# A change to a kernel

A Trainium2 kernel in Tile for eight cores. Each change is traced through the code before it is run; then its result is given, and at the end why.

## The inputs

From the reference program:

~~~python
kernel_name = 'mk_vit_tower_d2_tok_img512_r4_e273f9'
~~~

The reference program's inputs, by name, type and shape, before any split over the cores:

~~~text
x: bfloat16 [128, 2, 104, 104]
L0_tok_gamma: bfloat16 [10, 104, 104]
L0_tok_beta: bfloat16 [10, 104, 104]
L0_tok_W: bfloat16 [128, 10, 8, 8]
L0_tok_b: bfloat16 [128]
L0_attn_positions: bfloat16 [256, 128]
L0_attn_scales: bfloat16 [256]
L0_attn_values: bfloat16 [256, 128]
L0_attn_W_out: bfloat16 [128, 128]
L0_attn_b_out: bfloat16 [128]
L0_ffn_weight: bfloat16 [128, 128]
L1_ffn_router_w: bfloat16 [64, 128]
L1_ffn_bias: bfloat16 [64]
L1_ffn_shared_w_gate: bfloat16 [2, 64, 128]
L1_ffn_shared_w_up: bfloat16 [2, 64, 128]
L1_ffn_shared_w_down: bfloat16 [2, 128, 64]
L1_ffn_w_gate: bfloat16 [64, 64, 128]
L1_ffn_w_up: bfloat16 [64, 64, 128]
L1_ffn_w_down: bfloat16 [64, 128, 64]
~~~

## The kernel

This version passes the check below. Parts that the changes do not touch are left out, as marked.

~~~python
import numpy as np
import concourse.bass as bass
from concourse import mybir
FP = mybir.dt.float32
BF = mybir.dt.bfloat16
HF = mybir.dt.float16
FR = mybir.dt.float32r
AL = mybir.AluOpType
AF = mybir.ActivationFunctionType
AX = mybir.AxisListType
NB = 16
NP = 169
T = NB * NP
U = 338
NU = T // U
TT = 114
TO = (0, 112, 224)
E = 64
CAP = 4056.0
GRP = [list(range(8))]
# ... lines 21 to 24 left out
def kernel(tc, ins, outs):
    nc = tc.nc
    out = outs[0]
    V, S, G, PE, SY = nc.vector, nc.scalar, nc.gpsimd, nc.tensor, nc.sync
    outf = out[:, :, :].rearrange("b t d -> (b t) d")
    mask_np = np.zeros((80, 13, 104), np.float32)
    for s in range(5):
        for dy in range(8):
            m = np.ones((13, 104), np.float32)
# ... lines 34 to 41 left out
            for cc in range(2):
                mask_np[s * 16 + cc * 8 + dy] = m
    ind_np = np.zeros((128, 3, 16), np.float32)
    for p in range(128):
        b, q = p // 8, p % 4
        ind_np[p, 0, b] = 1
        ind_np[p, 1, b] = float(q == 0)
        ind_np[p, 2, b] = float(q == 3)
    utr_np = (np.arange(338)[None, :] >= np.arange(TT)[:, None]).astype(np.float32)
    tri_np = np.zeros((8, 64, 8), np.float32)
    for k in range(8):
        tri_np[k, :, :k] = 1
    vv = np.ones(128) / np.sqrt(128.0)
    cen = np.eye(128) - np.outer(vv, vv)
    w_ = vv.copy()
    w_[127] -= 1.0
    rot = (np.eye(128) - 2.0 * np.outer(w_, w_) / (w_ @ w_)) @ cen
    rot[127, :] = 0
    rot_d = nc.inline_tensor(np.ascontiguousarray(rot.T).astype(np.float32), name="rot_d")
    row_np = np.zeros((1, 512), np.float32)
# ... lines 62 to 65 left out
    ident_d = nc.inline_tensor(np.eye(128, dtype=np.float32), name="ident_d")
    mask_d = nc.inline_tensor(mask_np.reshape(80, 1352).astype(mybir.dt.np(BF)), name="mask_d")
    ind_d = nc.inline_tensor(ind_np.reshape(128, 48), name="ind_d")
    utr_d = nc.inline_tensor(utr_np.astype(mybir.dt.np(BF)), name="utr_d")
    tri_d = nc.inline_tensor(tri_np, name="tri_d")
    scr = nc.dram_tensor("scr", (8, LP), BF)
    gbs = nc.dram_tensor("gbs", (2, 8, 13520), BF)
    gates_d = nc.dram_tensor("gates_d", (E, T), BF)
    SC = float(1.0 / np.sqrt(512.0))
    x = ins["x"]
    with tc.sbuf_pool(name="cst", bufs=1) as C:
        man = {mybir.EngineType.PE, mybir.EngineType.Activation, mybir.EngineType.DVE, mybir.EngineType.Pool}
        pro = tc.manual_schedule()
        pro.__enter__()
        S.preload_act_table_set("natural_log_exp_and_others")
        zt = C.tile([8, GU], BF, name="zt")
        V.memset(zt[:], 0.0)
        SY.dma_start(out=scr[:, GU:LP - GU].rearrange("d (r x) -> d r x", x=104),
                     in_=x[:, :, :, :].rearrange("b c (py dy) x -> dy (b c py) x", dy=8))
        identf = C.tile([128, 128], FP, name="identf")
        identb = C.tile([128, 128], BF, name="identb")
        identh = C.tile([128, 128], HF, name="identh")
        cmat = C.tile([128, 128], FR, name="cmat")
        S.dma_start(out=scr[:, 0:GU], in_=zt[:])
        S.dma_start(out=scr[:, LP - GU:], in_=zt[:])
        for k, nm_ in enumerate(("L0_tok_gamma", "L0_tok_beta")):
            G.dma_start(out=gbs[k].rearrange("d (r x) -> d r x", x=104), in_=ins[nm_][:, :, :].rearrange("c (py dy) x -> dy (c py) x", dy=8))
        G.dma_start(out=identf[:], in_=ident_d[:, :])
        onesm = C.tile([128, 128], BF, name="onesm")
        V.memset(onesm[:], 1.0 / 128)
        onesf = C.tile([128, 128], FP, name="onesf")
# ... lines 97 to 106 stand in the diff
        V.memset(e7[:], 1e-7)
        VW = C.tile([128, 2, 128], HF, name="VW")
        VWc = C.tile([128, 2, 128], HF, name="VWc")
# ... lines 110 to 116 stand in the diff
        WD = C.tile([128, 33, 128], BF, name="WD")
        h = C.tile([128, T], FR, name="h")
        hf = h[:].bitcast(FP)
        x2 = C.tile([128, T], FP, name="x2")
        x4 = C.tile([128, T], HF, name="x4")
        triT = C.tile([64, 8], FP, name="triT")
# ... lines 123 to 130 stand in the diff
            return PS.tile([128, 512], FP, name=n, tag="b", bufs=4)
        def ppc(n):
            return PS.tile([128, 512], FP, name=n, tag="pc", bufs=3)
        def schedule(gens, order):
# ... lines 135 to 151 stand in the diff
            yield
            pv = PS.tile([128, 512], FP, name="pv", tag="v", bufs=1)
            rs_ = W.tile([128, U], FP, name="rs_")
            PE.matmul(pv[:, 0:n], onesm[:], sq[:, 0:n], start=True, stop=True)
# ... lines 156 to 162 stand in the diff
        wap = tc.sbuf_pool(name="wa", bufs=3)
        WA = wap.__enter__()
        cvp = tc.sbuf_pool(name="cv", bufs=1)
        P = cvp.__enter__()
        xs2 = NT.tile([128, 2, 26, 104], BF, name="xs2", tag="nat")
        SY.dma_start(out=xs2[:, 0], in_=x[:, :, :, :].rearrange("b c (q y) x -> (b c q) y x", q=4))
        wn = P.tile([128, 640], BF, name="wn")
        G.dma_start(out=wn[:], in_=ins["L0_tok_W"][:, :, :, :].rearrange("e c a b -> e (c a b)"))
        mk = P.tile([80, 1352], BF, name="mk")
        G.dma_start(out=mk[:], in_=mask_d[:, :])
        ind = P.tile([128, 3, 16], FP, name="ind")
        S.dma_start(out=ind[:], in_=ind_d[:, :].rearrange("p (a b) -> p a b", a=3))
        bcol = P.tile([128, 1], BF, name="bcol")
        G.dma_start(out=bcol[:], in_=ins["L0_tok_b"][:].rearrange("(p o) -> p o", o=1))
        cmr = P.tile([128, 128], FR, name="cmr")
        cmr32 = P.tile([128, 128], FP, name="cmr32")
        G.dma_start(out=cmr32[:], in_=rot_d[:, :])
        row = P.tile([1, 512], FP, name="row")
        G.dma_start(out=row[:], in_=row_d[:, :])
        gam = P.tile([80, 1352], BF, name="gam")
        bet = P.tile([80, 1352], BF, name="bet")
        for k, t_ in enumerate((gam, bet)):
            G.dma_start(out=t_[:], in_=bass.AP(tensor=gbs[:, :, :].tensor, offset=k * 108160, ap=[[1352, 10], [13520, 8], [1, 1352]]))
        xgb = [P.tile([128, 2, 1352], HF, name=f"xgb{i}") for i in range(4)]
        x1b = [P.tile([128, U], HF, name=f"x1b{i}") for i in range(3)]
        wT = P.tile([128, 8, 128], BF, name="wT")
        V.memset(wT[:], 0.0)
# ... lines 190 to 193 left out
        V.tensor_copy(identb[:], identf[:])
        V.tensor_copy(identh[:], identf[:])
        V.tensor_copy(cmr[:], cmr32[:])
        V.tensor_scalar(out=cmat[:], in0=identf[:], scalar1=-1.0 / 128, scalar2=None, op0=AL.add)
        wnv = wn[:].rearrange("e (k dx) -> e k dx", dx=8)
        pw = PS.tile([128, 1024], BF, name="pw", tag="b", bufs=4)
        for dx in range(8):
            PE.transpose(pw[0:80, dx * 128:dx * 128 + 128], wnv[:, :, dx], identb[:])
# ... lines 202 to 210 left out
        SY.dma_start(out=sc1[:], in_=ins["L0_attn_scales"][:].rearrange("(o d) -> o d", o=1).to_broadcast([128, 256]))
        xt = P.tile([80, NB, 1352], BF, name="xt")
        sv = scr[:, :]
        def load_xt(b0, nb):
            for s, (ysh, xsh) in enumerate(((0, 0), (4, -4), (4, 4), (-4, -4), (-4, 4))):
                for cc in range(2):
                    for dyd, nd in (((0, 8),) if s == 0 else ((0, 4), (4, 4))):
                        ysrc = dyd + ysh
                        base = GU + (ysrc // 8) * 104 + xsh + cc * 1352 + b0 * 2704
                        a = bass.AP(tensor=sv.tensor, offset=(ysrc % 8) * LP + base, ap=[[LP, nd], [2704, nb], [1, 1352]])
                        p0 = s * 16 + cc * 8 + dyd
# ... lines 222 to 225 left out
        SY.dma_start(out=triT[:], in_=tri_d[bass.ds(pid, 1), :, :].rearrange("o p f -> (o p) f"))
        SY.dma_start(out=utr[:], in_=utr_d[:, :])
# ... lines 228 to 232 left out
        SY.dma_start(out=rbb[:], in_=ins["L1_ffn_bias"][:].rearrange("(o d) -> o d", o=1).to_broadcast([128, 64]))
        st = P.tile([128, 2, 9], FP, name="st")
        xjunk = NT.tile([128, 26, 104], BF, name="xjunk", tag="nat")
        S.activation(xs2[:, 1], xs2[:, 0], AF.Square, accum_out=st[:, 1, 0:1])
        S.activation(xjunk[:], xs2[:, 0], AF.Copy, accum_out=st[:, 0, 0:1])
        S.copy(wT[0:80].rearrange("p a b -> p (a b)"), pw[0:80, :])
        pt = PS.tile([128, 1024], BF, name="ptw", tag="b", bufs=4)
        for a in range(2):
            PE.transpose(pt[:, a * 128:a * 128 + 128], pn[:, a, :], identb[:])
            PE.transpose(pt[:, 256 + a * 128:384 + a * 128], vn[:, a, :], identb[:])
        PE.transpose(pt[:, 512:640], won[:], identb[:])
        posT = P.tile([128, 256], HF, name="posT")
        onesq = P.tile([128, 256], HF, name="onesq")
        p32 = P.tile([128, 256], FP, name="p32")
        S.activation(p32[:], pt[:, 0:256], AF.Copy, scale=-2.0)
        vT_ = P.tile([128, 384], BF, name="vT_")
        S.copy(vT_[:], pt[:, 256:640])
        p2 = P.tile([128, 256], FP, name="p2")
        G.tensor_tensor(out=p2[:], in0=p32[:], in1=p32[:], op=AL.mult)
        pq = pmid("pq")
        PE.matmul(pq[:, 0:256], cmr32[:], p32[:], start=True, stop=False)
        pp = ppc("pp")
        PE.matmul(pp[0:1, 0:256], onesf[:, 0:1], p2[:], start=True, stop=True)
        prow = P.tile([1, 256], FP, name="prow")
        S.activation(prow[:], pp[0:1, 0:256], AF.Copy, scale=0.25)
        hi = P.tile([1, 256], HF, name="hi")
        S.copy(hi[:], prow[:])
        lo = P.tile([1, 256], FP, name="lo")
        G.tensor_tensor(out=lo[:], in0=prow[:], in1=hi[:], op=AL.subtract)
        PE.matmul(pq[:, 0:256], row[:, 0:128], prow[:], start=False, stop=True)
        def red(i, ysl, xsl):
            V.tensor_reduce(out=st[:, :, i:i + 1], in_=xs2[:, :, ysl, xsl], axis=AX.XY, op=AL.add)
        a4, z4, al = slice(0, 4), slice(100, 104), slice(0, 104)
        y0, y1, ya = slice(0, 4), slice(22, 26), slice(0, 26)
        mid = slice(4, 100)
# ... lines 268 to 279 left out
        V.tensor_tensor(out=st2[:, :, 0:1], in0=s_(1), in1=s_(2), op=AL.add)
        V.tensor_scalar(out=st2[:, :, 1:2], in0=s_(0), scalar1=5.0, scalar2=None, op0=AL.mult)
        V.scalar_tensor_tensor(out=st2[:, :, 0:1], in0=st2[:, :, 0:1], scalar=-2.0, in1=st2[:, :, 1:2], op0=AL.mult, op1=AL.add)
        V.tensor_tensor(out=s_(5), in0=s_(5), in1=s_(6), op=AL.add)
        V.scalar_tensor_tensor(out=st2[:, :, 1:2], in0=s_(3), scalar=-2.0, in1=s_(5), op0=AL.mult, op1=AL.subtract)
        V.tensor_tensor(out=s_(7), in0=s_(7), in1=s_(8), op=AL.add)
        V.scalar_tensor_tensor(out=st2[:, :, 2:3], in0=s_(4), scalar=-2.0, in1=s_(7), op0=AL.mult, op1=AL.subtract)
        for k in range(2):
            V.tensor_scalar(out=rs[:, k, :], in0=ind[:, 0, :], scalar1=st2[:, k, 0:1], scalar2=None, op0=AL.mult)
            V.scalar_tensor_tensor(out=rs[:, k, :], in0=ind[:, 1, :], scalar=st2[:, k, 1:2], in1=rs[:, k, :], op0=AL.mult, op1=AL.add)
            V.scalar_tensor_tensor(out=rs[:, k, :], in0=ind[:, 2, :], scalar=st2[:, k, 2:3], in1=rs[:, k, :], op0=AL.mult, op1=AL.add)
        gm = mk
        V.tensor_tensor(out=gm[:], in0=gam[:], in1=mk[:], op=AL.mult)
        pst = pmid("pst")
        PE.matmul(pst[:, 0:32], onesf[:], rs[:].rearrange("p a b -> p (a b)"), start=True, stop=True)
        mom = P.tile([128, 2, 16], FP, name="mom")
        V.tensor_scalar(out=mom[:].rearrange("p a b -> p (a b)"), in0=pst[:, 0:32], scalar1=1.0 / 108160, scalar2=None, op0=AL.mult)
        nm = P.tile([128, 16], FP, name="nm")
        rst = P.tile([128, 16], FP, name="rst")
        S.copy(posT[:], pq[:, 0:256])
        V.tensor_scalar(out=nm[:], in0=mom[:, 0, :], scalar1=-1.0, scalar2=None, op0=AL.mult)
        V.tensor_tensor(out=rst[:], in0=nm[:], in1=nm[:], op=AL.mult)
        V.tensor_tensor(out=rst[:], in0=mom[:, 1, :], in1=rst[:], op=AL.subtract)
        S.activation(rst[:], rst[:], AF.Ln, bias=e7[:])
        S.activation(rst[:], rst[:], AF.Exp, scale=-0.5)
# ... lines 305 to 308 left out
        pgb = pmid("pgb")
        for dx in range(8):
            PE.matmul(pgb[:, 0:169], wT[0:80, dx, :], gv[:, :, dx::8], start=dx == 0, stop=dx == 7)
        pgb2 = pmid("pgb2")
        for dx in range(8):
            PE.matmul(pgb2[:, 0:169], wT[0:80, dx, :], bv[:, :, dx::8], start=dx == 0, stop=dx == 7)
        def mul_image(b, e_, k=None):
            c = slice(0, 1352) if k is None else slice(k * 676, k * 676 + 676)
            e_.tensor_tensor(out=xgb[b // 2 % 4][0:80, b % 2, c], in0=xt[:, b, c], in1=gm[:, c], op=AL.mult)
        nmr = P.tile([128, 16], FP, name="nmr")
        V.tensor_tensor(out=nmr[:], in0=nm[:], in1=rst[:], op=AL.mult)
        for b, e_ in ((0, V), (1, V), (2, V), (3, G)):
# ... lines 321 to 324 left out
        V.tensor_scalar(out=Wb[:], in0=pgb2[:, 0:169], scalar1=bf32[:, 0:1], scalar2=None, op0=AL.add)
        pro.__exit__(None, None, None)
        def prep():
            yield
            pq2 = pmid("pq2")
# ... lines 330 to 332 left out
            S.copy(onesq[:], pq2[:, 0:256])
            for a in range(2):
                yield
                pv = pmid("pvw")
                PE.matmul(pv[:, 0:128], vT_[:, a * 128:a * 128 + 128], vT_[:, 256:384], start=True, stop=False)
                PE.matmul(pv[:, 0:128], onesm1[:], bo[:], start=False, stop=True)
                yield
                S.copy(VW[:, a, :], pv[:, 0:128])
                yield
                vmean = P.tile([128, 1], FP, name=f"vmean{a}")
                V.tensor_reduce(out=vmean[:], in_=VW[:, a, :], axis=AX.X, op=AL.add)
                V.tensor_scalar(out=vmean[:], in0=vmean[:], scalar1=-1.0 / 128, scalar2=None, op0=AL.mult)
                V.tensor_scalar(out=VWc[:, a, :], in0=VW[:, a, :], scalar1=vmean[:, 0:1], scalar2=None, op0=AL.add)
            yield
            S.copy(scl[:], sc1[:])
            S.copy(rb[:], rbb[:])
        def prep_ffn():
            yield
            wam = P.tile([128, 1], FP, name="wam")
            V.tensor_reduce(out=wam[:], in_=wf[:], axis=AX.X, op=AL.max, apply_absolute_value=True)
            yield
            pa = pmid("pa2")
            PE.transpose(pa[0:1, 0:128], wam[:], identf[:])
            yield
            am1 = P.tile([1, 1], FP, name="am1")
            V.tensor_reduce(out=am1[:], in_=pa[0:1, 0:128], axis=AX.X, op=AL.max)
            V.tensor_scalar(out=am1[:], in0=am1[:], scalar1=1e-12, scalar2=None, op0=AL.max)
            yield
            pb = pmid("pb2")
# ... lines 362 to 365 left out
            V.reciprocal(wsr[:, 1:2], wsr[:, 0:1])
# ... lines 367 to 372 left out
            pr = PS.tile([128, 1024], BF, name="pr", tag="b", bufs=4)
            PE.transpose(pr[:, 0:64], rwn[:], identb[0:64, 0:64])
            yield
            V.tensor_copy(rwT[:], pr[:, 0:64])
        offs = {}
        def pool_images():
            for u in range(NU):
# ... lines 380 to 383 left out
                for k in range(2):
                    b = u * 2 + k
                    G.tensor_scalar(out=off[:, k * 169:k * 169 + 169], in0=Wg[:], scalar1=nmr[:, b:b + 1], scalar2=1.0, op0=AL.mult, op1=AL.mult)
                G.tensor_tensor(out=off[:].rearrange("p (k n) -> p k n", k=2), in0=off[:].rearrange("p (k n) -> p k n", k=2), in1=Wb[:, None, :].to_broadcast([128, 2, 169]), op=AL.add)
                offs[u] = off
                if u >= 2 and u % 2 == 0:
                    for k in range(2):
                        yield
                        mul_image(2 * u + 1, G, k)
        def phase_a(u):
            sl = slice(u * U, (u + 1) * U)
# ... lines 395 to 400 left out
            pcv = pmid("pcv")
# ... lines 402 to 404 left out
            for k in range(2):
                b = u * 2 + k
                V.scalar_tensor_tensor(out=h[:, b * 169:b * 169 + 169], in0=pcv[:, k * 169:k * 169 + 169], scalar=rst[:, b:b + 1], in1=offs[u][:, k * 169:k * 169 + 169], op0=AL.mult, op1=AL.add)
            pc, rs_ = yield from layernorm(sl, U, cmr)
            yield
            x1 = x1b[u % 3]
            V.tensor_tensor(out=x1[0:127], in0=pc[0:127, 0:U], in1=rs_[0:127], op=AL.mult)
            yield
            x1q = WA.tile([128, U], HF, name="x1q")
            G.tensor_tensor(out=x1q[:], in0=x1[:], in1=x1[:], op=AL.mult)
            yield
            pds = [pmid("pd0"), pmid("pd1")]
            dd = WA.tile([TT, 768], FP, name="dd", bufs=4)
            for k in range(3):
                o = pds[k // 2][0:TT, (k % 2) * 256:(k % 2) * 256 + 256]
                PE.matmul(o, x1[:, TO[k]:TO[k] + TT], posT[:], start=True, stop=False)
                PE.matmul(o, x1q[:, TO[k]:TO[k] + TT], onesq[:], start=False, stop=True)
            yield
            V.tensor_scalar(out=dd[:, 0:512], in0=pds[0][0:TT, :], scalar1=1e-18, scalar2=None, op0=AL.max)
            V.tensor_scalar(out=dd[:, 512:768], in0=pds[1][0:TT, 0:256], scalar1=1e-18, scalar2=None, op0=AL.max)
# ... lines 425 to 427 left out
            S.activation(dd[:], dd[:], AF.Exp, scale=0.5)
            yield
            S.activation(dd[:], dd[:], AF.Ln, bias=c01[0:TT])
            yield
            S.activation(dd[:], dd[:], AF.Exp, scale=-1.0)
            yield
            mx = WA.tile([TT, 3], FP, name="mx")
            sm = WA.tile([TT, 3], FP, name="sm")
            for k in range(3):
                ks = slice(k * 256, k * 256 + 256)
                V.tensor_tensor_reduce(out=dd[:, ks], in0=dd[:, ks], in1=scl[0:TT], scale=1.0, scalar=-3.0e38, op0=AL.mult, op1=AL.max, accum_out=mx[:, k:k + 1])
# ... lines 439 to 441 left out
            ee = WA.tile([TT, 768], HF, name="ee")
            for k in range(3):
                ks = slice(k * 256, k * 256 + 256)
                S.activation(ee[:, ks], dd[:, ks], AF.Exp, bias=mx[:, k:k + 1], accum_out=sm[:, k:k + 1])
            yield
            V.reciprocal(sm[:], sm[:])
            yield
            for k in range(3):
                ks = slice(k * 256, k * 256 + 256)
                G.tensor_scalar(out=ee[:, ks], in0=ee[:, ks], scalar1=sm[:, k:k + 1], scalar2=1.0, op0=AL.mult, op1=AL.mult)
            yield
            aT = WA.tile([128, 2, U], HF, name="aT")
            pt = PS.tile([128, 2, 512], HF, name="pt2", tag="b", bufs=4)
            for k in range(3):
                for a in range(2):
                    PE.transpose(pt[:, a, TO[k]:TO[k] + TT], ee[:, k * 256 + a * 128:k * 256 + a * 128 + 128], identh[0:TT, 0:TT])
            yield
            pc = ppc("pc")
            PE.matmul(pc[:, 0:U], cmat[:], h[:, sl], start=True, stop=False)
            yield
            V.tensor_copy(aT[:], pt[:, :, 0:U])
            yield
            for a in range(2):
                PE.matmul(pc[:, 0:U], VWc[:, a, :], aT[:, a, :], start=False, stop=a == 1)
            po = pmid("po0")
            for a in range(2):
                PE.matmul(po[:, 0:U], VW[:, a, :], aT[:, a, :], start=a == 0, stop=a == 1)
            yield
            V.tensor_tensor(out=h[:, sl], in0=hf[:, sl], in1=po[:, 0:U], op=AL.add)
            rs_ = yield from variance(pc, U, True)
            yield
            V.tensor_tensor(out=x2[:, sl], in0=pc[:, 0:U], in1=rs_[:], op=AL.mult)
            yield
            V.tensor_reduce(out=am[:, u:u + 1], in_=x2[:, sl], axis=AX.X, op=AL.max, apply_absolute_value=True)
        wts = (("L1_ffn_w_gate", "L1_ffn_shared_w_gate", WG), ("L1_ffn_w_up", "L1_ffn_shared_w_up", WU), ("L1_ffn_w_down", "L1_ffn_shared_w_down", WD))
        nats = {}
        def load_weights(k):
            nm_, sh_, W_ = wts[k]
            nat = NT.tile([128, 33, 128], BF, name="nat", tag="nat")
            if W_ is WD:
# ... lines 482 to 487 left out
        def background():
            for k in range(3):
                W_ = wts[k][2]
                for j0 in range(0, 33, 8):
# ... lines 492 to 494 left out
                    pt = PS.tile([128, 1024], BF, name="pte", tag="b", bufs=4)
                    for j in range(n):
                        PE.transpose(pt[:, j * 128:j * 128 + 128], nat[:, j0 + j, :], identb[:])
                    ev = (k * 5 + j0 // 8) % 2
                    yield
                    if j0 == 32 and W_ is WD:
                        (V.tensor_scalar_mul if ev else S.mul)(W_[:, 32, :], pt[:, 0:128], 0.5)
                    else:
                        (V.tensor_copy if ev else S.copy)(W_[:, j0:j0 + n, :].rearrange("p a b -> p (a b)"), pt[:, 0:n * 128])
        load_weights(0)
        load_weights(1)
        with tc.manual_schedule(engines=man):
            schedule([phase_a(u) for u in range(2)] + [prep()] + [phase_a(u) for u in range(2, NU)] + [pool_images(), prep_ffn()],
# ... lines 508 to 511 left out
            V.tensor_reduce(out=ax1[:], in_=am[:], axis=AX.X, op=AL.max)
            ev = P.tile([128, 8, 1], FP, name="ev")
            with tc.collective(replica_groups=GRP, shared_outs=[ev[:]], sems=1) as cc:
                (recv,) = cc.sems
                cc.remote_dma_broadcast_einops(ev[:], ax1[:], remote_sem=recv, repeat="R p f -> S p R f")
                cc.wait_inc(recv, 16, acquire=[ev[:]])
            bg = background()
            for _ in range(12):
                next(bg)
            load_weights(2)
            for _ in range(2):
                next(bg)
            amc = P.tile([128, 1], FP, name="amc")
            V.tensor_reduce(out=amc[:], in_=ev[:].rearrange("p a b -> p (a b)"), axis=AX.X, op=AL.max)
            pa = pmid("pa3")
            PE.transpose(pa[0:1, 0:128], amc[:], identf[:])
            g1 = P.tile([1, 1], FP, name="g1")
            V.tensor_reduce(out=g1[:], in_=pa[0:1, 0:128], axis=AX.X, op=AL.max)
            V.tensor_scalar(out=g1[:], in0=g1[:], scalar1=1e-12, scalar2=None, op0=AL.max)
            pb = pmid("pb3")
            PE.matmul(pb[:, 0:1], onesf[0:1, :], g1[:], start=True, stop=True)
            V.tensor_copy(ga[:, 0:1], pb[:, 0:1])
            V.reciprocal(ga[:, 1:2], ga[:, 0:1])
            V.tensor_scalar(out=ga[:, 2:3], in0=ga[:, 1:2], scalar1=448.0, scalar2=None, op0=AL.mult)
            V.tensor_scalar(out=ga[:, 3:4], in0=ga[:, 0:1], scalar1=wcs[:, 0:1], scalar2=1.0 / 448.0, op0=AL.mult, op1=AL.mult)
        cvp.__exit__(None, None, None)
        wap.__exit__(None, None, None)
        rtp = tc.sbuf_pool(name="rt", bufs=1, reuse_waits="tile")
# ... lines 540 to 546 stand in the diff
            hs = h[:, sl]
            hsf = hf[:, sl]
            yield
            xs = WB.tile([128, U], FP, name="xs")
            V.tensor_scalar(out=xs[:], in0=x2[:, sl], scalar1=ga[:, 2:3], scalar2=None, op0=AL.mult)
            xq = WB.tile([128, U], BF, name="xq")
            q_ = e4m3(nc, WB, xq[:], xs, [128, U], "x")
            for d_ in (0.42, 0.42, 0.25):
                yield
                next(q_)
            yield
            po = pmid("pof")
# ... lines 559 to 638 stand in the diff
            yield
# ... lines 640 to 708 stand in the diff
            chunks.append((c0, n))
            c0 += n
        def gates(c):
# ... lines 712 to 726 stand in the diff
            pos = {}
            todo = []
            def load_gates(c, q):
                c0, n = chunks[c]
                gb8 = P.tile([128, 4, 512], BF, name="gb", bufs=8)
                j = order[q]
                for e in range(2):
                    SY.dma_start(out=gb8[e * 64:e * 64 + 64, :, 0:n], in_=bass.AP(tensor=gd.tensor, offset=(2 * j + e) * T + c0, ap=[[0, 64], [2 * T, 4], [1, n]]))
                gbt[c, j // 4] = gb8
            def up(i):
# ... lines 737 to 744 stand in the diff
                S.activation(sg[:, 0:n], ph[:, 0:n], AF.Silu)
                if i % 4 == 1:
                    us = P.tile([128, 512], BF, name="us")
                    S.copy(us[:, 0:n], pu[:, 0:n])
                    st_[i] = (sg, us, n)
                else:
                    st_[i] = (sg, pu, n)
            def mul(i):
                sg, u_, n = st_[i]
                hu = P.tile([128, 512], BF, name="hu", bufs=LAG + 5)
                V.tensor_tensor(out=hu[:, 0:n], in0=sg[:, 0:n], in1=u_[:, 0:n], op=AL.mult)
                st_[i] = hu
            def gate(i):
                c, q = items[i]
                n = chunks[c][1]
                j = order[q]
                hu = st_[i]
                if j < 32:
                    gb = gbt[c, j // 4][:, j % 4, :]
                    hg = P.tile([128, 512], BF, name="hg", bufs=6)
                    (G if i % 2 else V).tensor_tensor(out=hg[:, 0:n], in0=hu[:, 0:n], in1=gb[:, 0:n], op=AL.mult)
                    st_[i] = hg
            def down(i, slot):
# ... lines 768 to 774 stand in the diff
                    return
                m = n // 4
                fT = P.tile([128, 512], BF, name="fT", bufs=2)
                V.tensor_tensor(out=fT[:, 0:n], in0=hf[:, c0:c0 + n], in1=po[:, 0:n], op=AL.add)
# ... lines 779 to 788 stand in the diff
                        cc.remote_dma_broadcast_einops(ev[:], mine[:], remote_sem=recv, repeat="R p f -> S p R f")
                        cc.wait_inc(recv, 16, acquire=[ev[:]])
                def tail3():
                    ov = outf.rearrange("(r t) d -> r t d", r=8)[:, c0:c0 + n, :].rearrange("r (p k) d -> p r (k d)", k=4)
                    SY.dma_start(out=ov, in_=ev[:])
# ... lines 794 to 802 stand in the diff
                        load_gates(*loads[nl])
                        nl += 1
                    if i < NI:
                        up(i)
                    tgt = min(i - 2, NI - 1) if i >= NI else min(i - 2, int((i - LAG) * 1.2))
                    if 0 <= i - 1 < NI:
                        mul(i - 1)
                    k = 0
                    while gt <= tgt and (gt == 0 or k < 3):
                        gate(gt)
                        gt += 1
                        k += 1
                    while dn < gt - 2 or (i >= NI and dn < gt):
                        down(dn, i)
                        dn += 1
                    for e in [e for e in todo if e[0] <= i]:
                        e[1]()
                        todo.remove(e)
# ... lines 821 to 826 stand in the diff
    for _ in e4m3(nc, P, dst, xs, shape, tag):
        pass
def e4m3(nc, P, dst, xs, shape, tag):
    V = nc.vector
    K = float(2 ** 20 + 1)
    Mg = float(1.5 * 2 ** 14)
    d = P.tile(shape, FP, name="qd" + tag)
    V.scalar_tensor_tensor(out=d[:], in0=xs[:], scalar=K, in1=xs[:], op0=AL.mult, op1=AL.subtract)
    yield
    V.scalar_tensor_tensor(out=d[:], in0=xs[:], scalar=K, in1=d[:], op0=AL.mult, op1=AL.subtract)
    yield
    V.tensor_scalar(out=dst, in0=d[:], scalar1=Mg, scalar2=Mg, op0=AL.add, op1=AL.subtract)
    yield
~~~

## The check

Each version is built for the chip and then run in the instruction-level simulator with its race detector on. The run must end, and the outputs must be finite and agree with the reference within bounds. A version can fail by a data race, a semaphore race, a deadlock, NaN or inf, wrong values, a read of memory that it has not written, or a refusal by the build. The simulator fills memory that was never written with NaN and refuses most reads of bytes that still belong to an earlier tile. Tile gives a tile its slot at its first write; tiles of one tag take their slots in the order in which the code first writes them, while other ready work may be reordered; a deadlock over slots is found when the kernel is built.

## Change 1, to the kernel above

~~~diff
--- before.py
+++ after.py
@@ -97,10 +97,10 @@
         V.memset(onesf[:], 1.0)
         onesm1 = C.tile([1, 128], BF, name="onesm1")
         V.memset(onesm1[:], 1.0)
-        zrow = C.tile([1, U], BF, name="zrow")
-        V.memset(zrow[:], 0.0)
         eps5 = C.tile([128, 1], FP, name="eps5")
         V.memset(eps5[:], 1e-5)
+        lsc = C.tile([128, 1], FP, name="lsc")
+        V.memset(lsc[:], float(0.5 * np.log(SC)))
         c01 = C.tile([128, 1], FP, name="c01")
         V.memset(c01[:], 0.1)
         e7 = C.tile([128, 1], FP, name="e7")
@@ -110,7 +110,7 @@
         scl = C.tile([128, 256], FP, name="scl")
         wq = C.tile([128, 128], BF, name="wq")
         wcs = C.tile([128, 1], FP, name="wcs")
-        rwT = C.tile([128, 64], FP, name="rwT")
+        rwT = C.tile([128, 64], BF, name="rwT")
         rb = C.tile([128, 64], FP, name="rb")
         WG = C.tile([128, 33, 128], BF, name="WG")
         WU = C.tile([128, 33, 128], BF, name="WU")
@@ -123,8 +123,6 @@
         am = C.tile([128, NU], FP, name="am")
         ga = C.tile([128, 4], FP, name="ga")
         utr = C.tile([TT, 338], BF, name="utr")
-        onesw = C.tile([TT, 338], BF, name="onesw")
-        V.memset(onesw[:], 1.0)
         psum = tc.psum_pool(name="ps", bufs=2)
         PS = psum.__enter__()
         def pmid(n):
@@ -135,17 +133,17 @@
             for g_ in gens:
                 next(g_)
             for d in order:
-                next(gens[int(d, 16)], None)
+                next(gens[int(d, 36)], None)
             assert all(next(g_, None) is None for g_ in gens)
         work = tc.sbuf_pool(name="wk", bufs=4)
         W = work.__enter__()
-        def layernorm(sl, n, cm):
+        def layernorm(sl, n, cm, bias=0.0):
             yield
             pc = ppc("pc")
             PE.matmul(pc[:, 0:n], cm[:], h[:, sl], start=True, stop=True)
-            rs_ = yield from variance(pc, n)
+            rs_ = yield from variance(pc, n, bias=bias)
             return pc, rs_
-        def variance(pc, n, par=False):
+        def variance(pc, n, par=False, bias=0.0):
             yield
             sq = W.tile([128, U], HF, name="sq")
             S.activation(sq[:, 0:n], pc[:, 0:n], AF.Square)
@@ -156,7 +154,7 @@
             yield
             S.activation(rs_[:, 0:n], pv[:, 0:n], AF.Ln, bias=eps5[:])
             yield
-            S.activation(rs_[:, 0:n], rs_[:, 0:n], AF.Exp, scale=-0.5)
+            S.activation(rs_[:, 0:n], rs_[:, 0:n], AF.Exp, scale=-0.5, bias=bias)
             return rs_
         natp = tc.sbuf_pool(name="nt", bufs=2, side="right")
         NT = natp.__enter__()
@@ -540,7 +538,7 @@
         R = rtp.__enter__()
         wbp = tc.sbuf_pool(name="wb", bufs=3, reuse_waits="tile")
         WB = wbp.__enter__()
-        vT = R.tile([64, T], FP, name="vT")
+        vT = R.tile([64, T], BF, name="vT")
         rk = R.tile([64, T], FP, name="rk")
         def phase_b(u):
             sl = slice(u * U, (u + 1) * U)
@@ -559,80 +557,35 @@
             PE.matmul(po[:, 0:U], wq[:], xq[:], start=True, stop=True)
             yield
             V.scalar_tensor_tensor(out=hs, in0=po[:, 0:U], scalar=ga[:, 3:4], in1=hsf, op0=AL.mult, op1=AL.add)
-            pc, rs_ = yield from layernorm(sl, U, cmat)
-            yield
-            x3 = WB.tile([128, U + 4], HF, name="x3")
+            pc, rs_ = yield from layernorm(sl, U, cmat, lsc[:])
+            yield
+            x3 = x3s[u]
             G.memset(x3[:, U:U + 4], 0.0)
             V.tensor_tensor(out=x3[:, 0:U], in0=pc[:, 0:U], in1=rs_[:], op=AL.mult)
             yield
-            en = WB.tile([86, 4, 170], HF, name="en", bufs=4)
-            xtk = WB.tile([86, 4, 128], HF, name="xtk", bufs=6)
-            pss = [pmid("ps0"), pmid("ps1")]
-            nm2 = WB.tile([86, 4], FP, name="nm2", bufs=4)
+            pc = ppc("pc")
             for b in range(2):
-                for k in range(2):
-                    o = b * 169 + k * 86
-                    PE.matmul(pss[b][0:86, k * 169:k * 169 + 169], x3[:, o:o + 86], x3[:, b * 169:b * 169 + 169], start=True, stop=True, skip_group_check=True)
-            ptk = PS.tile([128, 1024], HF, name="ptk", tag="b", bufs=4)
+                PE.matmul(pc[:, b * 169:b * 169 + 169], cmat[:], h[:, u * U + b * 169:u * U + b * 169 + 169], start=b == 0, stop=False, skip_group_check=True)
             for b in range(2):
-                for k in range(2):
-                    PE.transpose(ptk[0:86, (b * 2 + k) * 128:(b * 2 + k) * 128 + 128], x3[:, b * 169 + k * 86:b * 169 + k * 86 + 86], identh[:])
-            yield
-            for b in range(2):
-                V.tensor_reduce(out=nm2[:, b * 2:b * 2 + 2], in_=pss[b][0:86, 0:338].rearrange("p (k n) -> p k n", k=2), axis=AX.X, op=AL.max, negate=True)
-            yield
-            V.tensor_scalar(out=nm2[:], in0=nm2[:], scalar1=SC, scalar2=None, op0=AL.mult)
-            yield
-            rsum = WB.tile([86, 4], FP, name="rsum", bufs=4)
-            for b in range(2):
-                for k in range(2):
-                    i = b * 2 + k
-                    S.activation(en[:, i, 0:169], pss[b][0:86, k * 169:k * 169 + 169], AF.Exp, scale=SC, bias=nm2[:, i:i + 1], accum_out=rsum[:, i:i + 1])
-            yield
-            S.copy(xtk[:].rearrange("p a b -> p (a b)"), ptk[0:86, 0:512])
-            yield
-            V.reciprocal(rsum[:], rsum[:])
-            yield
-            for i in range(2):
-                G.tensor_scalar(out=en[:, i, 0:169], in0=en[:, i, 0:169], scalar1=rsum[:, i:i + 1], scalar2=1.0, op0=AL.mult, op1=AL.mult)
-            yield
-            for i in range(2, 4):
-                V.tensor_scalar(out=en[:, i, 0:169], in0=en[:, i, 0:169], scalar1=rsum[:, i:i + 1], scalar2=None, op0=AL.mult)
-            yield
-            et = WB.tile([86, 2, 340], HF, name="et")
-            pet = PS.tile([128, 2, 512], HF, name="pet", tag="b", bufs=4)
-            for b in range(2):
-                for k, nn in ((0, 86), (1, 83)):
-                    for r, mn in ((0, 86), (1, 83)):
-                        PE.transpose(pet[0:mn, r, b * 170 + k * 86:b * 170 + k * 86 + nn], en[0:nn, b * 2 + k, r * 86:r * 86 + mn], identh[0:nn, 0:nn])
-            yield
-            pc = ppc("pc")
-            PE.matmul(pc[:, 0:U], cmat[:], hs, start=True, stop=False)
-            yield
-            for r, mn in ((0, 86), (1, 83)):
-                S.copy(et[0:mn, r, :].rearrange("p (b n) -> p b n", b=2)[:, :, 0:169], pet[0:mn, r, 0:340].rearrange("p (b n) -> p b n", b=2)[:, :, 0:169])
-            yield
-            for dst, st0 in ((pc, False), (None, True)):
-                if dst is None:
-                    dst = po = pmid("po1")
-                for b in range(2):
-                    for r, mn in ((0, 86), (1, 83)):
-                        PE.matmul(dst[:, b * 169:b * 169 + 169], xtk[0:mn, b * 2 + r, :], et[0:mn, r, b * 170:b * 170 + 169], start=st0 and r == 0, stop=st0 and r == 1, skip_group_check=True)
-                if not st0:
-                    PE.matmul(pc[:, 0:U], onesm1[:], zrow[:], start=False, stop=True)
-            yield
-            V.tensor_tensor(out=hs, in0=hsf, in1=po[:, 0:U], op=AL.add)
-            rs_ = yield from variance(pc, U, True)
+                if b:
+                    yield
+                for r in range(2):
+                    PE.matmul(pc[:, b * 169:b * 169 + 169], xtks[u][:, b, r, :], ets[u][:, b, r, 0:169], start=False, stop=r == 1, skip_group_check=True)
+            rs_ = yield from variance(pc, U)
             yield
             x4f = WB.tile([128, U], FP, name="x4f")
             V.tensor_tensor(out=x4f[:], in0=pc[:, 0:U], in1=rs_[:], op=AL.mult)
+            yield
+            G.tensor_copy(x4[:, sl], x4f[:])
+            yield
+            xlo = WB.tile([128, U], HF, name="xlo")
+            G.tensor_tensor(out=xlo[:], in0=x4f[:], in1=x4[:, sl], op=AL.subtract)
             yield
             pl = pmid("pl")
             lgt = WB.tile([TT, 3, 64], FP, name="lgt")
             for k in range(3):
-                PE.matmul(pl[0:TT, k * 64:k * 64 + 64], x4f[:, TO[k]:TO[k] + TT], rwT[:], start=True, stop=True)
-            yield
-            G.tensor_copy(x4[:, sl], x4f[:])
+                PE.matmul(pl[0:TT, k * 64:k * 64 + 64], x4[:, u * U + TO[k]:u * U + TO[k] + TT], rwT[:], start=True, stop=False)
+                PE.matmul(pl[0:TT, k * 64:k * 64 + 64], xlo[:, TO[k]:TO[k] + TT], rwT[:], start=False, stop=True)
             yield
             m8 = WB.tile([TT, 3, 8], FP, name="m8", bufs=4)
             V.tensor_tensor(out=lgt[:], in0=pl[0:TT, 0:192].rearrange("p (a b) -> p a b", a=3), in1=rb[0:TT, None, :].to_broadcast([TT, 3, 64]), op=AL.add)
@@ -640,69 +593,113 @@
             for k in range(3):
                 V.max(m8[:, k, :], lgt[:, k, :])
             msk = WB.tile([TT, 3, 64], BF, name="msk", bufs=5)
-            eg = WB.tile([TT, 3, 64], FP, name="eg", bufs=4)
-            nmx = WB.tile([TT, 3], FP, name="nmx", bufs=4)
-            zz = WB.tile([TT, 3], FP, name="zz", bufs=4)
-            s6 = WB.tile([TT, 3], FP, name="s6", bufs=4)
-            e6 = WB.tile([TT, 3, 6], FP, name="e6", bufs=4)
-            yield
-            V.tensor_scalar(out=nmx[:].rearrange("p (a b) -> p a b", b=1), in0=m8[:, :, 0:1], scalar1=-1.0, scalar2=None, op0=AL.mult)
-            V.tensor_tensor(out=e6[:], in0=m8[:, :, 0:6], in1=m8[:, :, 0:1].to_broadcast([TT, 3, 6]), op=AL.subtract)
-            yield
-            S.activation(e6[:], e6[:], AF.Exp)
-            for k in range(3):
-                S.activation(eg[:, k], lgt[:, k], AF.Exp, bias=nmx[:, k:k + 1], accum_out=zz[:, k:k + 1])
+            eg = WB.tile([TT, 6, 64], FP, name="eg", bufs=4)
+            gn = WB.tile([TT, 3, 64], BF, name="gn", bufs=4)
+            s6 = WB.tile([TT, 6], FP, name="s6", bufs=4)
+            yield
+            G.tensor_tensor(out=eg[:, 3:6], in0=lgt[:], in1=m8[:, :, 0:1].to_broadcast([TT, 3, 64]), op=AL.subtract)
             yield
             V.tensor_tensor(out=msk[:], in0=lgt[:], in1=m8[:, :, 5:6].to_broadcast([TT, 3, 64]), op=AL.is_ge)
             yield
-            V.tensor_reduce(out=s6[:], in_=e6[:], axis=AX.X, op=AL.add)
-            yield
-            V.scalar_tensor_tensor(out=s6[:], in0=zz[:], scalar=1e-9, in1=s6[:], op0=AL.mult, op1=AL.add)
-            yield
-            V.reciprocal(s6[:], s6[:])
-            yield
-            for k in range(3):
-                V.scalar_tensor_tensor(out=eg[:, k], in0=eg[:, k], scalar=s6[:, k:k + 1], in1=msk[:, k], op0=AL.mult, op1=AL.mult)
-            mc, mc2 = mcs[u], mcs[u + 1]
-            yield
-            G.tensor_tensor(out=mc2[:], in0=mc[:], in1=msk[:, 2], op=AL.add)
-            for k in range(2):
-                G.tensor_tensor(out=mc2[0:112, :], in0=mc2[0:112, :], in1=msk[0:112, k], op=AL.add)
-            yield
-            pt = pmid("plT")
-            for k in range(3):
-                PE.transpose(pt[0:64, TO[k]:TO[k] + TT], eg[:, k], identf[0:TT, 0:TT])
-            yield
-            S.copy(vT[:, sl], pt[0:64, 0:U])
-            yield
             prk = pmid("prk")
-            PE.matmul(prk[0:64, 0:U], mc[:], onesw[:, 0:U], start=True, stop=False)
-            PE.matmul(prk[0:64, 0:U], msk[0:112, 0], utr[0:112, 0:U], start=False, stop=False)
+            PE.matmul(prk[0:64, 0:U], msk[0:112, 0], utr[0:112, 0:U], start=True, stop=False)
             PE.matmul(prk[0:64, 112:U], msk[0:112, 1], utr[0:112, 0:U - 112], start=False, stop=False)
             PE.matmul(prk[0:64, 224:U], msk[:, 2], utr[:, 0:U - 224], start=False, stop=True)
             yield
-            S.copy(rk[:, sl], prk[0:64, 0:U])
-        mcs = [WB.tile([TT, 64], BF, name=f"mc{u}", bufs=1) for u in range(NU + 1)]
-        V.memset(mcs[0][:], 0.0)
+            S.activation(eg[:, 0:3], eg[:, 3:6], AF.Exp)
+            nexp.append(u)
+            if len(nexp) == NU:
+                S.preload_act_table_set("silu_and_others")
+            yield
+            G.tensor_tensor(out=eg[:, 3:6], in0=eg[:, 0:3], in1=msk[:], op=AL.mult)
+            yield
+            if u:
+                S.activation(rk[:, sl], prk[0:64, 0:U], AF.Identity, bias=rk[:, u * U - 1:u * U])
+            else:
+                S.copy(rk[:, sl], prk[0:64, 0:U])
+            yield
+            V.tensor_reduce(out=s6[:], in_=eg[:], axis=AX.X, op=AL.add)
+            yield
+            V.scalar_tensor_tensor(out=s6[:, 3:6], in0=s6[:, 0:3], scalar=1e-9, in1=s6[:, 3:6], op0=AL.mult, op1=AL.add)
+            yield
+            V.reciprocal(s6[:, 3:6], s6[:, 3:6])
+            yield
+            G.tensor_tensor(out=gn[:], in0=eg[:, 3:6], in1=s6[:, 3:6].rearrange("p (a b) -> p a b", b=1).to_broadcast([TT, 3, 64]), op=AL.mult)
+            yield
+            pt = PS.tile([128, 1024], BF, name="plT", tag="b", bufs=4)
+            for k in range(3):
+                PE.transpose(pt[0:64, TO[k]:TO[k] + TT], gn[:, k], identb[0:TT, 0:TT])
+            yield
+            S.copy(vT[:, sl], pt[0:64, 0:U])
+        nexp = []
+        x3s = [WB.tile([128, U + 4], HF, name="x3", bufs=NU) for u in range(NU)]
+        ens = [WB.tile([86, 2, 2, 172], HF, name="en", bufs=NU) for u in range(NU)]
+        xtks = [WB.tile([86, 2, 2, 128], HF, name="xtk", bufs=NU) for u in range(NU)]
+        ets = [WB.tile([86, 2, 2, 170], HF, name="et", bufs=NU) for u in range(NU)]
+        def image(u, b):
+            x3, en, xtk, et = x3s[u], ens[u][:, b], xtks[u][:, b], ets[u][:, b]
+            yield
+            pss = pmid("ps0")
+            for k in range(2):
+                o = b * 169 + k * 86
+                PE.matmul(pss[0:86, k * 169:k * 169 + 169], x3[:, o:o + 86], x3[:, b * 169:b * 169 + 169], start=True, stop=True, skip_group_check=True)
+            yield
+            nm2 = WB.tile([86, 2], FP, name="nm2", bufs=6)
+            V.tensor_reduce(out=nm2[:], in_=pss[0:86, 0:338].rearrange("p (k n) -> p k n", k=2), axis=AX.X, op=AL.max, negate=True)
+            yield
+            rsum = WB.tile([86, 2], FP, name="rsum", bufs=6)
+            for k in range(2):
+                S.activation(en[:, k, 0:169], pss[0:86, k * 169:k * 169 + 169], AF.Exp, bias=nm2[:, k:k + 1], accum_out=rsum[:, k:k + 1])
+            yield
+            V.reciprocal(rsum[:], rsum[:])
+            yield
+            G.memset(en[:, :, 169:172], 0.0)
+            for k in range(2):
+                G.tensor_scalar(out=en[:, k, 0:169], in0=en[:, k, 0:169], scalar1=rsum[:, k:k + 1], scalar2=1.0, op0=AL.mult, op1=AL.mult)
+            yield
+            ptk = PS.tile([128, 1024], HF, name="ptk", tag="b", bufs=4)
+            for k in range(2):
+                PE.transpose(ptk[0:86, k * 128:k * 128 + 128], x3[:, b * 169 + k * 86:b * 169 + k * 86 + 86], identh[:])
+            yield
+            pet = PS.tile([128, 1024], HF, name="pet", tag="b", bufs=4)
+            for k, nn in ((0, 86), (1, 83)):
+                for r in range(2):
+                    PE.transpose(pet[0:86, r * 512 + k * 86:r * 512 + k * 86 + nn], en[0:nn, k, r * 86:r * 86 + 86], identh[0:nn, 0:nn])
+            yield
+            S.activation(xtk.rearrange("p a b -> p (a b)"), ptk[0:86, 0:256], AF.Copy, scale=float(SC ** -0.5))
+            yield
+            S.copy(et[:, :, 0:169], pet[0:86, :].rearrange("p (r n) -> p r n", r=2)[:, :, 0:169])
+            if b:
+                yield
+                po = pmid("po1")
+                for b_ in range(2):
+                    for r in range(2):
+                        PE.matmul(po[:, b_ * 169:b_ * 169 + 169], xtks[u][:, b_, r, :], ets[u][:, b_, r, 0:169], start=r == 0, stop=r == 1, skip_group_check=True)
+                yield
+                sl = slice(u * U, (u + 1) * U)
+                V.tensor_tensor(out=h[:, sl], in0=hf[:, sl], in1=po[:, 0:U], op=AL.add)
         with tc.manual_schedule(engines=man):
-            schedule([phase_b(u) for u in range(NU)] + [bg],
-                ('0001010101021021020132103221102310243130224033204554002413054013430141506466315713015821464725522547'
-                 '7228352250333501033611630024300462246146117687414665414852151527700235503387051870615002163276233763'
-                 '2104130460642206564321103524533724121274477351311727654705746653882262828054483684730483548076178586'
-                 '716554333724355671622475641624744356567463537657765355744674567677665577675776667777'))
+            schedule([phase_b(u) for u in range(NU)] + [image(u, b) for u in range(NU) for b in range(2)] + [bg],
+                ('01o0102001231213402032405011034051214251o215230826938249385697886o739894o369735783891a9b28ac9bdac4db'
+                 '5a6ac3be6bde0fccefaadfdbe0afbebdafbcddccfd9c4ff75497fo4oeeeo0e5454gohg6h05go5hijgig1j6gih1hojhigigjb'
+                 'j1hhbgiiijihjjjo06o6o0610671k0l7ok012lk7d1lk2dkkl32l7lf7k1f32kll17kmnlm43nhm4hn0mmm0n2nn4m0m321nn00n'
+                 '2oo51mjj232534523406134l21406l3576n524n7506732563567153767260450331176450576411435364422634452211755'
+                 '0326761424367607550213407713664577246617725362574375773454675676'))
         cnt = R.tile([128, 1], FP, name="cnt")
-        V.memset(cnt[:], 0.0)
-        V.tensor_copy(cnt[0:64, :], rk[:, T - 1:T])
         ev2 = R.tile([128, 8, 1], FP, name="ev2")
-        with tc.collective(replica_groups=GRP, shared_outs=[ev2[:]], sems=1) as cc:
-            (recv,) = cc.sems
-            cc.remote_dma_broadcast_einops(ev2[:], cnt[:], remote_sem=recv, repeat="R p f -> S p R f")
-            cc.wait_inc(recv, 16, acquire=[ev2[:]])
         pre = R.tile([64, 8], FP, name="pre")
         thr = R.tile([64, 1], FP, name="thr")
-        V.tensor_tensor(out=pre[:], in0=ev2[0:64].rearrange("p a b -> p (a b)"), in1=triT[:], op=AL.mult)
-        V.tensor_reduce(out=thr[:], in_=pre[:], axis=AX.X, op=AL.add)
-        V.tensor_scalar(out=thr[:], in0=thr[:], scalar1=-1.0, scalar2=CAP, op0=AL.mult, op1=AL.add)
+        def counts():
+            V.memset(cnt[:], 0.0)
+            V.tensor_copy(cnt[0:64, :], rk[:, T - 1:T])
+            with tc.collective(replica_groups=GRP, shared_outs=[ev2[:]], sems=1) as cc:
+                (recv,) = cc.sems
+                cc.remote_dma_broadcast_einops(ev2[:], cnt[:], remote_sem=recv, repeat="R p f -> S p R f")
+                cc.wait_inc(recv, 16, acquire=[ev2[:]])
+        def thresholds():
+            V.tensor_tensor(out=pre[:], in0=ev2[0:64].rearrange("p a b -> p (a b)"), in1=triT[:], op=AL.mult)
+            V.tensor_reduce(out=thr[:], in_=pre[:], axis=AX.X, op=AL.add)
+            V.tensor_scalar(out=thr[:], in0=thr[:], scalar1=-1.0, scalar2=CAP, op0=AL.mult, op1=AL.add)
         gT = R.tile([64, T], BF, name="gT")
         chunks, c0 = [], 0
         for n in (400, 512, 512, 512, 512, 256):
@@ -712,15 +709,14 @@
             c0, n = chunks[c]
             V.scalar_tensor_tensor(out=gT[:, c0:c0 + n], in0=rk[:, c0:c0 + n], scalar=thr[:, 0:1], in1=vT[:, c0:c0 + n], op0=AL.is_le, op1=AL.mult)
             SY.dma_start(out=gates_d[:, c0:c0 + n], in_=gT[:, c0:c0 + n])
-        gates(0)
         wbp.__exit__(None, None, None)
         natp.__exit__(None, None, None)
-        psum.__exit__(None, None, None)
         order = [32] + list(range(32))
         items = [(c, q) for c in range(len(chunks)) for q in range(33)]
         NI = len(items)
-        LAG = 12
-        with tc.sbuf_pool(name="ew", bufs=4, reuse_waits="tile") as P, tc.psum_pool(name="ep", bufs=2, reuse_waits="tile") as PS:
+        LAG = 22
+        FIRST = 9
+        with tc.sbuf_pool(name="ew", bufs=4, reuse_waits="tile") as P:
             gd = gates_d[:, :]
             st_ = {}
             gbt = {}
@@ -737,8 +733,8 @@
                 c, q = items[i]
                 c0, n = chunks[c]
                 j = order[q]
-                ph = PS.tile([128, 512], FP, name="ph", bufs=3)
-                pu = PS.tile([128, 512], FP, name="pu", bufs=3)
+                ph = ppc("ph")
+                pu = pmid("pu")
                 PE.matmul(ph[:, 0:n], WG[:, j, :], x4[:, c0:c0 + n], start=True, stop=True)
                 PE.matmul(pu[:, 0:n], WU[:, j, :], x4[:, c0:c0 + n], start=True, stop=True)
                 sg = P.tile([128, 512], BF, name="sg")
@@ -768,7 +764,7 @@
                 c, q = items[i]
                 c0, n = chunks[c]
                 if q == 0:
-                    pos[c] = PS.tile([128, 512], FP, name="po", bufs=1)
+                    pos[c] = PS.tile([128, 512], FP, name="po", tag="v", bufs=1)
                 po = pos[c]
                 PE.matmul(po[:, 0:n], WD[:, order[q], :], st_[i][:, 0:n], start=q == 0, stop=q == 32)
                 if q < 32:
@@ -779,10 +775,10 @@
                 mine = P.tile([m, 512], BF, name=f"mine{m}", bufs=2)
                 ev = P.tile([m, 8, 512], BF, name=f"evo{m}", bufs=3 if m == 128 else 1)
                 def tail1():
-                    pt = PS.tile([128, 512], BF, name="pt", bufs=1)
+                    pt = PS.tile([128, 1024], BF, name="pt", tag="b", bufs=4)
                     for k in range(4):
                         PE.transpose(pt[0:m, k * 128:k * 128 + 128], fT[:, k:n:4], identb[:])
-                    S.copy(mine[:], pt[0:m, :])
+                    S.copy(mine[:], pt[0:m, 0:512])
                 def tail2():
                     with tc.collective(replica_groups=GRP, shared_outs=[ev[:]], sems=1) as cc:
                         (recv,) = cc.sems
@@ -794,9 +790,12 @@
                 todo.extend([(slot + 2, tail1), (slot + 4, tail2), (slot + 14, tail3)])
             with tc.manual_schedule():
                 loads = [(c, q) for c in range(len(chunks)) for q in range(1, 33, 4)]
-                nl, gt, dn, nc_ = 0, 0, 0, 1
+                nl, gt, dn, nc_ = 0, 0, 0, 0
+                counts()
                 for i in range(NI + LAG + 30):
-                    while nc_ < len(chunks) and i >= 33 * nc_ - 28:
+                    if i == FIRST:
+                        thresholds()
+                    while nc_ < len(chunks) and i >= max(33 * nc_ - 28, FIRST):
                         gates(nc_)
                         nc_ += 1
                     while nl < len(loads) and loads[nl][0] * 33 + loads[nl][1] <= i + 18 and loads[nl][0] < nc_:
@@ -821,6 +820,7 @@
                 assert dn == NI and not todo
         rtp.__exit__(None, None, None)
         work.__exit__(None, None, None)
+        psum.__exit__(None, None, None)
 def quant(nc, P, dst, src, sc, shape, tag):
     xs = P.tile(shape, FP, name="qx" + tag)
     nc.vector.tensor_scalar(out=xs[:], in0=src, scalar1=sc, scalar2=448.0, op0=AL.mult, op1=AL.min)
~~~

### Trace

1. The diff in order.
- Constants: `zrow` and `onesw` go, `lsc` = 0.5·ln(SC) comes, `rwT` becomes BF.
- `schedule` reads base 36. `layernorm` and `variance` gain `bias`.
- `vT` becomes BF.
- `phase_b`: the attention moves to `image(u, b)`, with `x3s`, `ens`, `xtks` and `ets` at eight slots each. Router logits use `x4` plus `xlo`. Rank is carried through `rk[:, u*U-1:u*U]`.
- A new order string and a preload of `silu_and_others` after the eighth Exp.
- `counts()` and `thresholds()` move into the FFN schedule, as does `gates(0)` (FIRST=9). LAG goes from 12 to 22.
- The FFN PSUM pool goes. `ph` uses tag pc, `pu` and `pt` tag b, `po` tag v, and `psum` exits last.

2. Removed names. `zrow` was read by the closing matmul on `pc`, `onesw` by the `mc` matmul; both lines go. Other printed lines read neither.

3. Do the generators finish? `next(g_, None) is None` holds for a yielding generator too, so the assert would not catch a short string. `phase_b` has 36 yields (layernorm at 7 to 11, x3 after 12, new pc after 13, second half after 14, prk after 27, rk after 30, vT after 36). Images have 9 yields for b=0 and 11 for b=1. The need is 8·36 + 8·9 + 8·11 = 448. The string has 464 characters, 16 of them 'o'. Digit 0 counts to 36, as does 1. No segment is dropped.

4. Is x3 written before an image reads it, and et before phase_b does?
- u=0: the twelfth '0' stands right before the first '8'. The ninth '8' and ninth '9' end in line one, and the thirteenth '0' is in line two ("de0f").
- u=4: in "43nhm4hn" the thirteenth '4' comes first, then h's tenth, then 4's fourteenth, then h's eleventh. h had its ninth earlier.
- u=7: the twelfth '7' ("17k") precedes the first 'm'; m and n have nine each before "357".
Every reader follows its writer.

5. Could the in-place update of `h` reach `cmat` too early? Both halves of `cmat[:] @ h` are in segment 13; the add to `h` is the eleventh step of image b=1. For u=5, "51mjj" puts 13 before j's tenth and eleventh. u=2 has "12lk7d1lk2d". The old h is read first.

6. The rank chain needs the thirtieth step of u-1 before that of u. In line four, '0' reaches thirty at "7260", '1' at "6411", '2' at "5221". In line five '3' is index 0-based 1, '4' 9, '5' 17, '6' 29, '7' 40. The order holds. The first matmul covers 0:U with start; the later ones add 112:U and 224:U.

7. PSUM bits in the new `pc`: b=0 starts, b=1 has start=False. The Trainium skill's PSUM page says a first matmul clears bits over the whole bank and that a later one overwrites where they are clear. Columns 169:338 are clear, so b=1 overwrites and then accumulates. No second start hits this tile. The h operand is now 169 float32r columns, an odd count; the skill does not say that this is restricted, so a small doubt stays.

8. Unwritten cells? `en` is 172 wide, columns 169:172 are set to zero, and `r*86:r*86+86` ends at 172. `x3` is read to 169+172 = 341 of 342, and 338:342 is memset. Rows 83 to 85 of `et` for r=1 are zeros, so the extra rows of `xtk` (another image's tokens for b=0, the memset zeros for b=1, all finite) add nothing. `pet` is read to 169 of 86+83 written.

9. Values. x3 carries sqrt(SC), so scores carry SC, and `xtk` is rescaled by SC^-0.5. LN columns have zero mean, so no centring is needed on the product. `x4` + `xlo` keeps about twice fp16's bits, and `rwT` came from BF data. `s6` holds the full sum and the masked sum, the same normalisation. Token overlap 112–113 in `plT` is overwritten with equal values. G touches SBUF only.

10. Activation set: the preload follows the eighth segment 28; every Ln and Exp of phases and images precedes it. The skill's ScalarE page says cheap functions such as copy and identity are in every set, which covers the later Identity and Copy.

11. PSUM slots: b 4 + pc 3 + v 1 = 8 banks. At the start of line five prk is live for u=3,4,5; 3 releases before 7 takes pl, then 4 before 6 takes prk. In the FFN, `pu(i)` needs `pu(i-4)`, last read by `mul` at slot i-3 at the latest (every fourth one by `S.copy` in its own slot). No cycle.

12. Does LAG=22 starve a slot? `hu` has 27. mul(27) at i=28 needs hu(0), read by down(0) at i=24 (tgt 2, gt 3). `hg`: two outstanding plus three is five of six. `gb`: load 8 (item 34) is issued at i=16 into the slot of items 1–4, whose gate(4) comes at i=26. SY blocks until then, but gates 0 to 4 need only load 0, already queued ahead. With LAG=12 gate(4) came after that load as well, in the same trip. It waits, not hangs.

13. FIRST: at i=9 `thresholds`, then gates(0) and gates(1) (max(5,9)); loads need c < nc_, so no gate row is read from DRAM before its store is issued. The first gate is at i=22.

14. FFN space, padded to 32 bytes. C: weights 25344, h/x2/x4 27040, rest about 6464 with a GU of 128 (its line is left out). W: 8320. R: 21760. ew: sg 4096, us 4096, hu 27648, gb 32768, hg 6144, fT 2048, mine 6144, evo 24576+16384 = 123904. Sum about 212800, against about 208 KiB. It just fits; one more hu would not.

15. No fault was found. The riskiest places are the space total and the odd float32r width, either of which would show as a build refusal. The riskiest new access is the read of `rk[:, u*U-1:u*U]`, closed by the order of the thirtieth steps. The forecast is a pass.

Verdict before the run: it passes the check (chance of passing: 69 in 100).

### Result

The version deadlocked.

~~~text
concourse.bass_interp.DeadlockException: Deadlock detected!
Tile eg_2112 (needed by I-2139, InstTensorTensor from kernel.py::600) is waiting for a slot of tag 'eg' (without tag= or offset=, a tile's tag is its name) of pool 'wb' (bufs=4); all of that tag's slots are held by eg_1904, eg_1984, eg_2025, eg_2065.
Tile pl_2179 (needed by I-2181, InstMatmult from kernel.py::587) is waiting for a slot of tag 'b' of pool 'ps' (bufs=4); all of that tag's slots are held by prk_2135, prk_2145, prk_2158, prk_2170.
If the tiles on a line above must be live at the same time, raise bufs= for their tag or give some of them another tag.
Core 0, ins I-2143, InstTensorTensor from kernel.py::600 deadlocked waiting for instruction I-2139, InstTensorTensor from kernel.py::600 to start in instruction I-2143
Core 0, ins I-2157, InstTensorTensor from kernel.py::614 deadlocked waiting for instruction I-2143, InstTensorTensor from kernel.py::600 to start in instruction I-2157
Core 0, ins I-2162, InstActivation from kernel.py::609 deadlocked waiting for instruction I-2143, InstTensorTensor from kernel.py::600 to complete in instruction I-2162
Core 0, ins I-2162, InstActivation from kernel.py::609 deadlocked waiting for instruction I-2139, InstTensorTensor from kernel.py::600 to start in instruction I-2162
Core 0, ins I-2164, InstTensorTensor from kernel.py::614 deadlocked waiting for instruction I-2157, InstTensorTensor from kernel.py::614 to start in instruction I-2164
Core 0, ins I-2165, InstActivation from kernel.py::617 deadlocked waiting for instruction I-2162, InstActivation from kernel.py::609 to start in instruction I-2165
Core 0, ins I-2169, InstTensorTensor from kernel.py::582 deadlocked waiting for instruction I-2164, InstTensorTensor from kernel.py::614 to start in instruction I-2169
Core 0, ins I-2174, InstActivation from kernel.py::609 deadlocked waiting for instruction I-2165, InstActivation from kernel.py::617 to start in instruction I-2174
[cut]
~~~

## Trying a fix

The message names a fifth `eg`, `eg_2112`, needed by I-2139 at line 600 (the Pool subtract into `eg[:, 3:6]`) while four are held. An `eg` lives from segment 25 to segment 34, where Pool reads it into `gn`. In the order string, counted from 0, segment 25 of u=0 to 3 stands at 297, 325, 345 and 364, of u=5 at 381, but segment 34 of u=0 only at 414. Pool keeps its order, so it waits for its own later read. The new order string with `bufs=4` set this off. The full `prk` slots follow: the second line's `pl_2179` waits behind ranks whose Activation queue is stuck. The message is cut. At 403, `eg` of u=0 to 6 are live: seven slots are needed. Moving digits would disturb the `pc`, `pv` and `s6` counts, so slots are added.

~~~diff
--- before.py
+++ after.py
@@ -594,5 +594,5 @@
                 V.max(m8[:, k, :], lgt[:, k, :])
             msk = WB.tile([TT, 3, 64], BF, name="msk", bufs=5)
-            eg = WB.tile([TT, 6, 64], FP, name="eg", bufs=4)
+            eg = WB.tile([TT, 6, 64], FP, name="eg", bufs=NU)
             gn = WB.tile([TT, 3, 64], BF, name="gn", bufs=4)
             s6 = WB.tile([TT, 6], FP, name="s6", bufs=4)
~~~

With NU = 8 each phase has its own `eg`, so no subtract waits for a later `gn`. Recounted over the order string, `s6`, `lgt`, tag b and tag pc peak at exactly their 4, 3, 4 and 3 slots, and `msk` and `gn` stay below. Pool wb grows by 6144 bytes to about 71400, far from full and closed before ew. The remaining risks, hidden so far, are the odd float32r width and numerical values. Chance of passing: 80 in 100.

The patched version was refused by the build.

~~~text
(Matmult: I-1452)Source Kernel "test_kernel:timed_kernel"File "kernel.py",line 568 [INTERNAL_ERROR] [NCC_IXCG864] ISA check failed - Please open a support ticket at https:/issues/new. You may also be able to obtain more information using the 'XLA_IR_DEBUG' and 'XLA_HLO_DEBUG' environment variables.
~~~

### A second try, on top of the first

The slot deadlock is gone and another fault it hid now shows: the build refuses I-1452, a matmul at line 568. Counting from the hunk that starts at 557, this is the `cmat[:]` product over `h[:, u * U + b * 169:u * U + b * 169 + 169]`. Both operands are float32r and the width is 169, odd; the `cmat` and `cmr` products over 338 columns, kept from the version that builds, differ mainly in that. This is the doubt of step 7. The message gives only a failed ISA check, so the odd width is likely rather than stated. A repair can supply the same sums in an even width. The per-image split is not needed, since both halves ran in one segment. The other 169-column matmuls that change 1 prints are of float16 operands.

~~~diff
--- before.py
+++ after.py
@@ -565,6 +565,5 @@
             yield
             pc = ppc("pc")
-            for b in range(2):
-                PE.matmul(pc[:, b * 169:b * 169 + 169], cmat[:], h[:, u * U + b * 169:u * U + b * 169 + 169], start=b == 0, stop=False, skip_group_check=True)
+            PE.matmul(pc[:, 0:U], cmat[:], h[:, sl], start=True, stop=False, skip_group_check=True)
             for b in range(2):
                 if b:
~~~

One matmul over 338 columns, as in `layernorm`, starts the bank and writes every column; the float16 products of both images then add to their own halves, so the sums stay the same. It stands in the same segment, before the add to `h`, so no count in the order string moves. The group check stays as change 1 had it. Left open are a further refusal behind this one and the values, which have not been compared yet. Chance of passing: 81 in 100.

The patched version passed the check.

The run confirms that eight `eg` slots end the deadlock and that one 338-column `cmat` product builds, races with nothing and gives the right values; the patched version was not run on a chip. It cures both faults. It gives up the per-image split of that product and 6144 bytes of pool wb, where seven slots would do. Width and start column changed together, so no run shows which of them the ISA check refused.

## Why change 1 failed

A tile takes its slot at its first write, by the check's text, and holds it until its last reader is done. If both ends run on one engine of `manual_schedule(engines=man)`, a release later in that engine's order cannot serve an earlier write. Before the change, `S.activation` wrote `eg` first, PE transposes read it last, and another order string kept four slots enough.

The second fault is one of instruction form. The refused line splits a float32r product into two halves of 169 columns, the second starting at column 169. The kept products over `U` start at column 0 and are 338 wide, and they build. The runs bear out only that the split form is refused and the whole one builds; no other form was tried, and that the odd width alone is refused is a likely reading. The float16 products may keep the halves, since they passed unchanged.

On a chip. The build stops while the instructions are being ordered, so no program exists and nothing reaches a chip.

The trace in hindsight. No step counted the slots of a WB tag against the order string; step 1 only notes that `x3s`, `ens`, `xtks` and `ets` have eight each. Step 11 ran slot counts over the PSUM tags and ended "No cycle", which says nothing of `eg`, whose line `eg = WB.tile([TT, 6, 64], FP, name="eg", bufs=4)` is in the diff. Step 3 tested the string only for totals, and step 6 only for the thirtieth steps, although the same digit counts answer the slot question.

Step 11's PSUM observations do recount correctly, provided Pool is not stuck. That proviso was never tested.

Step 7 saw the odd float32r width and left it as "a small doubt", and step 15 named it as a possible build refusal. The split that it doubted was the second fault, hidden until the deadlock was gone. The kernel before the change ran the same product over 338 columns, so the split deserved more weight in the forecast. Step 15's "No fault was found" is false, through the slot omission and through letting the split pass; its other worry, the space total, did not come true in the patched version.

To carry over. When a hand-written issue order and a tile's first and last users change, count for every rotating SBUF tag, as for PSUM, how many units pass the first write before the oldest passes its last read, and compare with `bufs`. If both ends are on one fixed-order engine and all of the tag's slots are still held at that write, one unit too many is a certain deadlock. When a float32r matmul is split, treat a new odd width or start column as a likely refusal and keep the form that is known to build.
